# Layer-norm reciprocal square root of the second attention phase moved from the Vector engine to GpSimd, with the normalisation rewritten to use the mean directly

A Trainium2 kernel in raw Bass, reviewed for correctness before it was run.

## The reference

~~~python
import numpy as np
import jax
import jax.numpy as jnp
def _softmax(x, axis=-1):
    return jax.nn.softmax(x, axis=axis)
def _gelu(x):
    return jax.nn.gelu(x, approximate=True)
def _silu(x):
    return jax.nn.silu(x)
def _sigmoid(x):
    return jax.nn.sigmoid(x)
def _layernorm(x, axis=-1, eps=1e-05):
    m = jnp.mean(x, axis=axis, keepdims=True)
    v = jnp.var(x, axis=axis, keepdims=True)
    return (x - m) / jnp.sqrt(v + eps)
def _scatter_add(tgt, idx, src, axis=0):
    return tgt.at[idx].add(src)
def _segment_sum(src, seg, n):
    return jax.ops.segment_sum(src, seg, n)
kernel_name = 'mk_hybrid_d1_jaxref_r8_e7793c'
def setup_inputs(seed: int=0):
    np.random.seed(seed)
    _w = jnp.asarray
    def _L0_attn_a_setup():
        import jax, jax.numpy as jnp
        import numpy as np
        D_MODEL = 128
        D_QK = 128
        NUM_HEADS = 16
        HEAD_DIM = D_QK // NUM_HEADS
        V_DIM = D_MODEL // NUM_HEADS
        B, S = (2, 256)
        key = jax.random.key(seed)
        ks = jax.random.split(key, 9)
        sc = 0.02
        return {'x': jax.random.normal(ks[0], (B, S, D_MODEL), dtype=jnp.float32), 'Wqk': jax.random.normal(ks[1], (D_MODEL, 2 * D_QK), dtype=jnp.float32) * sc, 'bqk': jax.random.normal(ks[2], (2 * D_QK,), dtype=jnp.float32) * sc, 'Wv': jax.random.normal(ks[3], (D_MODEL, D_MODEL), dtype=jnp.float32) * sc, 'bv': jax.random.normal(ks[4], (D_MODEL,), dtype=jnp.float32) * sc, 'Wn': jax.random.normal(ks[5], (D_MODEL, NUM_HEADS), dtype=jnp.float32) * sc, 'bn': jax.random.normal(ks[6], (NUM_HEADS,), dtype=jnp.float32) * sc, 'Wo': jax.random.normal(ks[7], (D_MODEL, D_MODEL), dtype=jnp.float32) * sc, 'bo': jax.random.normal(ks[8], (D_MODEL,), dtype=jnp.float32) * sc}
    _L0_attn_a_in = _L0_attn_a_setup()
    def _L0_attn_b_setup():
        import jax, jax.numpy as jnp
        import numpy as np
        D_MODEL = 128
        N_HEADS = 16
        key = jax.random.key(seed)
        ks = jax.random.split(key, 9)
        B, L, D = (4, 256, D_MODEL)
        s = 1.0 / np.sqrt(D)
        return {'x': jax.random.normal(ks[0], (B, L, D), dtype=jnp.float32), 'wq': jax.random.normal(ks[1], (D, D), dtype=jnp.float32) * s, 'bq': jnp.zeros((D,), dtype=jnp.float32), 'wk': jax.random.normal(ks[2], (D, D), dtype=jnp.float32) * s, 'bk': jnp.zeros((D,), dtype=jnp.float32), 'wv': jax.random.normal(ks[3], (D, D), dtype=jnp.float32) * s, 'bv': jnp.zeros((D,), dtype=jnp.float32), 'wo': jax.random.normal(ks[4], (D, D), dtype=jnp.float32) * s, 'bo': jnp.zeros((D,), dtype=jnp.float32)}
    _L0_attn_b_in = _L0_attn_b_setup()
    def _L0_ffn_setup():
        import math
        import jax, jax.numpy as jnp
        from jax import lax
        import numpy as np
        E = 16
        K = 2
        CF = 1.25
        key = jax.random.key(seed)
        k0, k1, k2, k3, k4 = jax.random.split(key, 5)
        B, S, D, H = (2, 256, 128, 128)
        scale = 0.02
        return {'x': jax.random.normal(k0, (B, S, D), dtype=jnp.float32), 'router_w': jax.random.normal(k1, (D, E), dtype=jnp.float32) * scale, 'gate_w': jax.random.normal(k2, (E, D, H), dtype=jnp.float32) * scale, 'up_w': jax.random.normal(k3, (E, D, H), dtype=jnp.float32) * scale, 'down_w': jax.random.normal(k4, (E, H, D), dtype=jnp.float32) * scale}
    _L0_ffn_in = _L0_ffn_setup()
    _d = {'L0_attn_a_x': _L0_attn_a_in['x'], 'L0_attn_a_Wqk': _L0_attn_a_in['Wqk'], 'L0_attn_a_bqk': _L0_attn_a_in['bqk'], 'L0_attn_a_Wv': _L0_attn_a_in['Wv'], 'L0_attn_a_bv': _L0_attn_a_in['bv'], 'L0_attn_a_Wn': _L0_attn_a_in['Wn'], 'L0_attn_a_bn': _L0_attn_a_in['bn'], 'L0_attn_a_Wo': _L0_attn_a_in['Wo'], 'L0_attn_a_bo': _L0_attn_a_in['bo'], 'L0_attn_b_wq': _L0_attn_b_in['wq'], 'L0_attn_b_bq': _L0_attn_b_in['bq'], 'L0_attn_b_wk': _L0_attn_b_in['wk'], 'L0_attn_b_bk': _L0_attn_b_in['bk'], 'L0_attn_b_wv': _L0_attn_b_in['wv'], 'L0_attn_b_bv': _L0_attn_b_in['bv'], 'L0_attn_b_wo': _L0_attn_b_in['wo'], 'L0_attn_b_bo': _L0_attn_b_in['bo'], 'L0_ffn_router_w': _L0_ffn_in['router_w'], 'L0_ffn_gate_w': _L0_ffn_in['gate_w'], 'L0_ffn_up_w': _L0_ffn_in['up_w'], 'L0_ffn_down_w': _L0_ffn_in['down_w']}
    _x0 = _d['L0_attn_a_x']
    _d['L0_attn_a_x'] = jax.random.normal(jax.random.fold_in(jax.random.key(seed), 1), (16, 512, 128), dtype=_x0.dtype)
    del _x0
    return _d
def reference(L0_attn_a_x, L0_attn_a_Wqk, L0_attn_a_bqk, L0_attn_a_Wv, L0_attn_a_bv, L0_attn_a_Wn, L0_attn_a_bn, L0_attn_a_Wo, L0_attn_a_bo, L0_attn_b_wq, L0_attn_b_bq, L0_attn_b_wk, L0_attn_b_bk, L0_attn_b_wv, L0_attn_b_bv, L0_attn_b_wo, L0_attn_b_bo, L0_ffn_router_w, L0_ffn_gate_w, L0_ffn_up_w, L0_ffn_down_w):
    def _L0_attn_a_ref(x, Wqk, bqk, Wv, bv, Wn, bn, Wo, bo):
        import jax, jax.numpy as jnp
        import numpy as np
        D_MODEL = 128
        D_QK = 128
        NUM_HEADS = 16
        HEAD_DIM = D_QK // NUM_HEADS
        V_DIM = D_MODEL // NUM_HEADS
        B, S = (2, 256)
        b, s, _ = x.shape
        qk = x @ Wqk + bqk
        v = x @ Wv + bv
        n = x @ Wn + bn
        qk = qk.reshape(b, s, 2, NUM_HEADS, HEAD_DIM)
        q, k = (qk[:, :, 0], qk[:, :, 1])
        v = v.reshape(b, s, NUM_HEADS, V_DIM)
        scores = jnp.einsum('bthd,bshd->bhts', q, k)
        mask = jnp.tril(jnp.ones((s, s), dtype=scores.dtype))
        n_exp = jnp.exp(jnp.transpose(n, (0, 2, 1)))
        attn = scores * mask / n_exp[:, :, :, None]
        ctx = jnp.einsum('bhts,bshd->bthd', attn, v)
        ctx = ctx.reshape(b, s, D_MODEL)
        return ctx @ Wo + bo
    def _L0_attn_b_ref(x, wq, bq, wk, bk, wv, bv, wo, bo):
        import jax, jax.numpy as jnp
        import numpy as np
        D_MODEL = 128
        N_HEADS = 16
        B, L, D = x.shape
        H = N_HEADS
        d_k = D // H
        scale = 1.0 / np.sqrt(d_k).astype(np.float32)
        def proj(w, b):
            return (x @ w.T + b).reshape(B, L, H, d_k).transpose(0, 2, 1, 3)
        Q = proj(wq, bq)
        K = proj(wk, bk)
        V = proj(wv, bv)
        scores = jnp.einsum('bhqd,bhkd->bhqk', Q, K) * scale
        u = min(L, max(1, int(np.log(L))))
        top_u = jax.lax.top_k(scores.max(axis=-1), u)[1]
        q_sel = jnp.take_along_axis(Q, top_u[..., None], axis=2)
        attn = jax.nn.softmax(jnp.einsum('bhud,bhkd->bhuk', q_sel, K) * scale, axis=-1)
        ctx = jnp.einsum('bhuk,bhkd->bhud', attn, V)
        bi = jnp.arange(B)[:, None, None]
        hi = jnp.arange(H)[None, :, None]
        padded = jnp.zeros((B, H, L, d_k), dtype=x.dtype).at[bi, hi, top_u].set(ctx)
        out = padded.transpose(0, 2, 1, 3).reshape(B, L, D)
        return out @ wo.T + bo
    def _L0_ffn_ref(x, router_w, gate_w, up_w, down_w):
        import math
        import jax, jax.numpy as jnp
        from jax import lax
        import numpy as np
        E = 16
        K = 2
        CF = 1.25
        B, S, D = x.shape
        xf = x.reshape(-1, D)
        T = B * S
        capacity = max(1, math.ceil(T * K / E * CF))
        Cbuf = K * capacity
        logits = xf @ router_w
        probs = jax.nn.softmax(logits, axis=-1)
        w, idx = lax.top_k(probs, K)
        oh = jax.nn.one_hot(idx, E, dtype=w.dtype)
        rank = jnp.cumsum(oh, axis=0) - oh
        myrank = jnp.sum(rank * oh, axis=-1)
        keep = myrank < capacity
        w = jnp.where(keep, w, 0.0)
        flat_e = idx.reshape(-1)
        flat_w = w.reshape(-1)
        keep_f = keep.reshape(-1)
        tok = jnp.repeat(jnp.arange(T, dtype=jnp.int32), K)
        ohk = jax.nn.one_hot(flat_e, E, dtype=jnp.int32) * keep_f[:, None].astype(jnp.int32)
        pos = jnp.cumsum(ohk, axis=0) - ohk
        slot = jnp.sum(pos * ohk, axis=-1)
        e_idx = jnp.where(keep_f, flat_e, E)
        dispatch = jnp.full((E + 1, Cbuf), T, dtype=jnp.int32).at[e_idx, slot].set(tok)
        wbuf = jnp.zeros((E + 1, Cbuf), dtype=w.dtype).at[e_idx, slot].set(flat_w)
        dispatch = dispatch[:E]
        wbuf = wbuf[:E]
        x_pad = jnp.concatenate([xf, jnp.zeros((1, D), xf.dtype)], axis=0)
        xe = x_pad[dispatch]
        gate = jnp.einsum('ecd,edh->ech', xe, gate_w)
        up = jnp.einsum('ecd,edh->ech', xe, up_w)
        hidden = jax.nn.silu(gate) * up
        out = jnp.einsum('ech,ehd->ecd', hidden, down_w)
        out = out * wbuf[:, :, None]
        combined = jnp.zeros((T + 1, D), dtype=xf.dtype).at[dispatch.reshape(-1)].add(out.reshape(-1, D))
        return combined[:T].reshape(B, S, D)
    x = L0_attn_a_x
    x = x + _L0_attn_a_ref(_layernorm(x, axis=-1), L0_attn_a_Wqk, L0_attn_a_bqk, L0_attn_a_Wv, L0_attn_a_bv, L0_attn_a_Wn, L0_attn_a_bn, L0_attn_a_Wo, L0_attn_a_bo)
    x = x + _L0_ffn_ref(_layernorm(x, axis=-1), L0_ffn_router_w, L0_ffn_gate_w, L0_ffn_up_w, L0_ffn_down_w)
    x = x + _L0_attn_b_ref(_layernorm(x, axis=-1), L0_attn_b_wq, L0_attn_b_bq, L0_attn_b_wk, L0_attn_b_bk, L0_attn_b_wv, L0_attn_b_bv, L0_attn_b_wo, L0_attn_b_bo)
    x = x + _L0_ffn_ref(_layernorm(x, axis=-1), L0_ffn_router_w, L0_ffn_gate_w, L0_ffn_up_w, L0_ffn_down_w)
    return x
_drawn_inputs = setup_inputs
def setup_inputs(seed=0):
    import zlib
    import numpy as np
    out = dict(_drawn_inputs(seed))
    spreads = {'L0_attn_b_bq': (0.0, 0.609),
     'L0_attn_b_bk': (0.0, 0.601),
     'L0_attn_b_bv': (0.0, 0.743),
     'L0_attn_b_bo': (0.0, 0.1)}
    factors = {'L0_attn_a_bn': 8.0,
     'L0_attn_a_bo': 2.681,
     'L0_ffn_router_w': 8.0,
     'L0_ffn_gate_w': 8.0,
     'L0_ffn_up_w': 8.0,
     'L0_ffn_down_w': 8.0}
    for name, (base, spread) in spreads.items():
        noise = np.random.default_rng([zlib.crc32(name.encode()), seed]).standard_normal(out[name].shape)
        drawn = base * np.exp(spread * noise) if base else spread * noise
        out[name] = jnp.asarray(drawn.astype(out[name].dtype))
    for name, factor in factors.items():
        out[name] = (out[name] * factor).astype(out[name].dtype)
    return out
~~~

## The kernel before

This version passed the check below.

Parts that the change does not touch are left out, as marked.

~~~python
from contextlib import ExitStack
import concourse.bass as bass
from concourse import mybir
F32 = mybir.dt.float32
BF16 = mybir.dt.bfloat16
I32 = mybir.dt.int32
U32 = mybir.dt.uint32
ALU = mybir.AluOpType
ACT = mybir.ActivationFunctionType
AX = mybir.AxisListType
P = 128
D = 128
H = 16
DH = D // H
GH = 4
NG = H // GH
E = 16
K = 2
B = 16
SEQ = 512
TB = SEQ // P
T = B * SEQ
NT = T // P
CAP = -(-T * K * 5 // (E * 4))
UT = 2
UR = UT * P
SPAN = K * CAP + UR
GU = 2
GT = GU * UT
NX = 4
HALFB = B // 2
FIRST = (0, HALFB, 0, HALFB)
LAST = (HALFB, B, HALFB, B)
END = (HALFB, B, B + HALFB, 2 * B)
UNITS = -(-(HALFB * SEQ * K // UR + E - 1) // (GU * NX)) * GU * NX
GRP = UNITS // GU
DUMMY = E * SPAN
UNSENT = DUMMY + UR
ZROW = UNITS * UR
MID = B // 2
TOPU = 6
QG = P // NG
UA = TB * NG
RING = 3
PAIRS = TB * H // 2
HALF = SEQ // 2
LOWEST = -3.0e38
SLOTU = 8
EPS = 1e-5
SCALE = float(DH) ** -0.5
CALLS = B + 3
LNMAX = -(-K * CAP // UR)
def build(nc, w, out):
    ctx = ExitStack()
    with ctx:
        def sb(name, shape, dt=F32):
            return ctx.enter_context(nc.sbuf_tensor(name, shape, dt))
        def pb(name):
            return ctx.enter_context(nc.psum_tensor(name, [P, 512], F32))
        def sem(name):
            return ctx.enter_context(nc.semaphore(name))
        dispA = nc.dram_tensor("dispA", [DUMMY + UR, D], F32).ap()
        dispB = nc.dram_tensor("dispB", [DUMMY + UR, D], F32).ap()
        disp = (dispA, dispB)
        ybufA = nc.dram_tensor("ybufA", [ZROW + P, D], F32).ap()
        ybufB = nc.dram_tensor("ybufB", [ZROW + P, D], F32).ap()
# ... lines 67 to 194 left out
        VSTEP = D + DH
        stm = [sb(f"stm{c}", [P, D]) for c in range(TB - 1)]
        ctxT = sb("ctxT", [P, SEQ])
        smax = [sb(f"smax{h}", [P, TB, H]) for h in range(2)]
        mT = sb("mT", [H, SEQ])
        m8 = sb("m8", [H, SLOTU])
        m8i = sb("m8i", [H, SLOTU], U32)
        m8f = sb("m8f", [H, SLOTU])
        idg = sb("idg", [H, H, SLOTU])
        idc = sb("idc", [P, 1])
        qsel = sb("qsel", [P, P])
        amax = sb("amax", [P, 1])
        aneg = sb("aneg", [P, 1])
        asum = sb("asum", [P, 1])
        ainv = sb("ainv", [P, 1])
        cxm = sb("cxm", [P, P])
        cwo = sb("cwo", [P, D])
        pair = [ctx.enter_context(nc.psum_tensor(f"pair{i}", [P, 2, 512], F32)) for i in range(RING)]
        bank = [pb(f"bank{i}") for i in range(2)] + [pair[i // 2][:, i % 2, :] for i in range(2 * RING)]
        names = ("w_in w_in2 vm_zero consts1 consts2 consts3 headof_done qbias_done ms0 ms1 wnr x_in0 x_in1 bias_added " + " ".join(f"{k}_{n}" for k in ("att", "ffn") for n in "xn_ready tp_done xT_ready".split()) + " stats moments rs rstd_ready "
                 ""
                 "x1_ready logits_done lmax_done lsub_done lexp_done lsum_done linv_done top_done topi_done topf_done oneh_done "
                 "rank_done rkoh_done rk_done ohnew_done ohsum_done keep_done sbase_done soff_done sval_done sgo_done slots_ready "
                 "w_ready sent0 sent1 counts_done tb table_done tables zeroed stored_all "
                 "xe_in0 xe_in1 xe_tp xeT_ready unit_w_ready gu_done silu_done hid_done y_done y_ready xe_in2 xe_in3 y_out0 y_out1 "
                 "slg_ready got0 got1 comb0 combined "
                 "n_done q_done k_done kv_done einv_ready qT_ready turns_ready kT_ready lefts past_done stats2 unit_w_act tok_ready vm_ready pv_done sc_done pT_ready state_done stm_ready ctxT_ready o_done "
                 "bproj_done qm_ready bkT_ready selrow_done xsel_done att_scaled ffn_scaled xselq_ready xctx_done xctx_ready bsc_done relu_done bmax_done kdiff_done vbias_done vout_done voutb_done mT_done mTs_done m8_done m8i_done m8f_done idg_done "
                 "idx_done idc_done sel_done qsel_done qsel_ready att_done amax_done aneg_done aexp_done aeT_done aeT_ready cx_done cx_ready "
                 "cw_done ainv_done cw_ready bo_done x_out settled xnf_free fetched")
        s = {n: sem(n) for n in names.split()}
        block = ctx.enter_context(nc.Block())
        def tiles_of(b):
            return bass.ds(b * TB, TB)
        x_b = w["x"].rearrange("b (t p) d -> b p t d", p=P)
        out_b = out.rearrange("b (t p) d -> b p t d", p=P)
        WLOADS = 20
        def settle(eng):
            eng.sem_inc(s["settled"], 1)
        AHEAD = 16
        def each_batch(eng, body):
            body(0, 0, 0, last=False)
            with eng.Fori(0, B // 2 - 2) as i:
                body(2 * i + 1, i, 1)
                body(2 * i + 2, i + 1, 0)
            body(B - 3, B // 2 - 2, 1)
            body(B - 2, B // 2 - 1, 0, fetch=False)
            body(B - 1, B // 2 - 1, 1, next=False, fetch=False)
        def each_batch_b(eng, body):
            body(0, 0, 0, last=False, before=False)
# ... lines 245 to 273 left out
        def _(sp):
            for h in range(2):
                sp.sem_inc(s[f"y_out{h}"], AHEAD)
            for dst, src in ((a_wq[:, :], w["a_Wqk"][:, 0:D]), (a_wk[:, :], w["a_Wqk"][:, D:2 * D]),
# ... lines 278 to 285 left out
                             (rt_w[:, :], w["f_router"])):
                sp.dma_start(dst, src).then_inc(s["w_in"], 16)
            for h in range(2):
                sp.dma_start(xs[:, tiles_of(h), :], x_b[h]).then_inc(s[f"x_in{h}"], 16)
            def x_ahead(i, h):
                sp.wait_ge(s[f"x_in{h}"], (i + 1) * 16)
                sp.dma_start(xs[:, tiles_of(2 * i + 2 + h), :], x_b[2 * i + 2 + h]).then_inc(s[f"x_in{h}"], 16)
            for h in range(2):
                x_ahead(0, h)
            for dst, src in ((f_w[:, :, 0:D], w["f_gate"].rearrange("e d h -> d e h")),
# ... lines 296 to 302 left out
                             (b_bo[:, :], w["b_bo"].rearrange("(a n) -> a n", a=1).to_broadcast([P, D]))):
                sp.dma_start(dst, src).then_inc(s["w_in2"], 16)
            with sp.Fori(1, B // 2 - 1) as i:
                for h in range(2):
                    x_ahead(i, h)
            sp.wait_ge(s["consts1"], 1)
            for area in disp:
                sp.dma_start(area[DUMMY:DUMMY + UR, :].rearrange("(p a) d -> p (a d)", a=UT), zeros[:, :]).then_inc(s["zeroed"], 16)
            for y in ybuf:
                sp.dma_start(y[ZROW:ZROW + P, :], zeros[:, 0:D]).then_inc(s["zeroed"], 16)
            for e in range(E):
                sp.wait_ge(s["sc_done"], e // 2 * UA + e % 2 * (UA // 2) + 1)
                sp.dma_start(dispB[e * SPAN:(e + 1) * SPAN, :].rearrange("(p a x) d -> p a (x d)", p=P, x=UT),
                             zeros[:, :].unsqueeze(1).to_broadcast([P, SPAN // UR, UT * D])).then_inc(s["zeroed"], 16)
            def load(seg, g):
                r = g % NX
# ... lines 319 to 360 left out
            for i in range(B):
                sp.wait_ge(s["combined"], i + 1 + B)
                sp.dma_start(out_b[i], xs[:, tiles_of(i), :]).then_inc(s["x_out"], 16)
            sp.wait_ge(s["x_out"], 16 * B)
        @block.gpsimd
        def _(pool):
# ... lines 367 to 369 left out
            pool.memset(onesb[:, :], 1.0)
            pool.memset(zeros[:, :], 0.0).then_inc(s["consts1"], 1)
            pool.memset(block8[:, :], 1.0)
            pool.memset(causal[:, :], 1.0)
# ... lines 374 to 376 left out
            pool.memset(ohsum[:, :], 0.0)
            pool.memset(vmyg[:, :], 0.0).then_inc(s["vm_zero"], 1)
            pool.memset(m8f[:, :], -1.0)
            for k in range(K):
                pool.memset(ksign[:, :, k], 2.0 * k - 1.0)
                pool.memset(kbase[:, :, k], float(CAP - 1 + k - UNSENT)).then_inc(s["ms0"], 1)
            pool.wait_ge(s["ms0"], K)
            pool.affine_select(out=ident[:, :], in_=ident[:, :], compare_op=ALU.not_equal, fill=1.0, base=0,
                               pattern=[[-1, P]], channel_multiplier=1)
# ... lines 386 to 394 left out
            pool.affine_select(out=bv, in_=bv, compare_op=ALU.is_ge, fill=0.0, base=0,
                               pattern=[[-DH, H], [0, DH]], channel_multiplier=1).then_inc(s["ms1"], 1)
            pool.wait_ge(s["ms1"], 1)
            pool.affine_select(out=bv, in_=bv, compare_op=ALU.is_ge, fill=0.0, base=DH - 1,
                               pattern=[[DH, H], [0, DH]], channel_multiplier=-1)
# ... lines 400 to 406 left out
            iota(mstep[:, :], 0, [[UR, LNMAX]], 0)
            iota(ebase[:, :], CAP, [[SPAN, E]], 0).then_inc(s["consts2"], 1)
            def send(g, i, h):
                pool.wait_ge(s["slots_ready"], g + 1)
# ... lines 411 to 419 left out
            def places(b, g, h):
                cols = slice(b * TB * K, (b + 1) * TB * K)
                pool.wait_ge(s["rk_done"], g + 2)
                if second(g):
                    pool.wait_ge(s["lefts"], 2 * nth_second(g) + 2)
                    pool.tensor_tensor(past_cap[:, :, :], rank[:, :, :], left[:, :, :], ALU.subtract).then_inc(s["past_done"], 1)
                    pool.wait_ge(s["past_done"], nth_second(g) + 1)
                    pool.tensor_scalar(keep[:, :, :], past_cap[:, :, :], 0.0, None, ALU.is_lt)
# ... lines 428 to 453 left out
            def add_bias(b, g, row):
                pool.wait_ge(s["att_xn_ready"], g + 1)
                xb = xs[:, tiles_of(b), :]
                pool.tensor_tensor(xb, xb, row[:, :].unsqueeze(1).to_broadcast([P, TB, D]), ALU.add).then_inc(s["bias_added"], 1)
            pool.wait_ge(s["w_in"], 16 * 13)
            def copies(seg, g):
                at = seg * GRP + g
                if g == 0:
                    pool.wait_ge(s["tables"], 2 * (seg + 1))
                    pool.wait_ge(s["w_in2"], 16 * 11)
                if at >= NX:
                    pool.wait_ge(s["y_done"], at - NX + 1)
# ... lines 466 to 469 left out
            def masked_v(b, h, c, first=False):
# ... lines 471 to 475 left out
                src = toks[h][:, c, D:2 * D].rearrange("p (g j d) -> p j g d", g=NG, j=GH)
                pool.tensor_copy(dst, src).then_inc(s["vm_ready"], 1)
            def attention_a(b, u, h, last=True, next=True, fetch=True, before=True):
                if last:
# ... lines 480 to 488 left out
                if before:
                    places(b - 2, b - 2, h)
            pool.wait_ge(s["vm_zero"], 1)
            for c in range(TB):
                masked_v(0, 0, c, True)
# ... lines 494 to 500 left out
                for h in range(2):
                    pool.wait_ge(s[f"y_out{h}"], AHEAD + 16 * (seg + 1) * GRP // 2)
            for g in range(NX):
                copies(1, g)
            stored(0)
            fetch(0, 0)
            fetch(1, 1)
            for h in range(2):
                sent(B // 2 - 1, h)
            def selected_rows(b):
                pool.wait_ge(s["idc_done"], b + 1)
                pool.tensor_scalar(sel[:, :], tokrow[:, :], idc[:, 0:1], None, ALU.is_equal).then_inc(s["selrow_done"], 1)
            def key_differences(n, k):
                pool.wait_ge(s["bkT_ready"], n + 1)
                pool.tensor_tensor(kTs[k][:, SEQ:], kTs[k][:, 0:HALF], kTs[k][:, HALF:SEQ], ALU.subtract).then_inc(s["kdiff_done"], 1)
            def normed(b, n, dst, kind, q, call):
                pool.wait_ge(s["rstd_ready"], call + 1)
                at = slice(q * TB, q * TB + TB)
                pool.tensor_tensor(dst[:, :, :], xs[:, tiles_of(b), :], rstd[:, at].unsqueeze(2).to_broadcast([P, TB, D]),
                                   ALU.mult).then_inc(s[kind + "_scaled"], 1)
                pool.wait_ge(s[kind + "_scaled"], n - B + 1)
                pool.tensor_tensor(dst[:, :, :], dst[:, :, :], nmr[:, at].unsqueeze(2).to_broadcast([P, TB, D]),
                                   ALU.add).then_inc(s[kind + "_xn_ready"], 1)
            def body(b, u, h, x, last=True, next=True, fetch_=True, before=True):
                if not next:
                    for g in range(NX):
                        copies(2, g)
                if fetch_:
                    if b + 2 == HALFB:
                        stored(1)
                    fetch(b + 2, h)
                if last:
                    selected_rows(b - 1)
                if next:
                    key_differences(b + 1, 1 - h)
                add_bias(b, b + B, b_bo)
                if before:
                    places(b - 2, b - 2 + B, h)
                    send(b - 2 + B, u - 1 + B // 2, h)
                    sent(u - 1 + B // 2, h)
                if last:
                    normed(b - 1, b - 1 + B, xnf[1 - h], "ffn", 0, b + 2 + CALLS)
                if fetch_:
                    normed(b + 2, b + 2 + B, xnb[(x + 2) % 4], "att", int(last), b + 2 + CALLS)
            normed(0, B, xnb[0], "att", 0, CALLS)
            normed(1, B + 1, xnb[1], "att", 0, CALLS + 1)
            key_differences(0, 0)
            each_four(pool, lambda b, u, h, x, last=True, next=True, fetch=True, before=True: body(b, u, h, x, last, next, fetch, before))
            selected_rows(B - 1)
            places(B - 2, 2 * B - 2, 0)
            send(2 * B - 2, B - 1, 0)
            normed(B - 1, 2 * B - 1, xnf[1], "ffn", 0, B + 2 + CALLS)
            places(B - 1, 2 * B - 1, 1)
            send(2 * B - 1, B - 1, 1)
            for g in range(NX):
                copies(3, g)
            stored(2)
            fetch(B, 0)
            fetch(B + 1, 1)
# ... lines 560 to 564 left out
        def _(act):
            act.wait_ge(s["w_in"], 16 * 13)
            act.activation(a_wnr[:, :].rearrange("p (h d) -> p h d", h=H),
                           a_wn[:, :].unsqueeze(2).to_broadcast([P, H, DH]), ACT.Copy).then_inc(s["wnr"], 1)
            act.activation(cols[:, 2:3], cols[:, 5:6], ACT.Copy, scale=-1.0).then_inc(s["wnr"], 1)
            act.wait_ge(s["wnr"], 2)
            def turned(n, kind, dst, src=bank[0]):
                act.wait_ge(s[kind + "_tp_done"], n + 1)
                act.activation(dst[:, :], src[:, :], ACT.Copy).then_inc(s[kind + "_xT_ready"], 1)
            def apply_norm(b, n, dst, kind, q, call):
                act.wait_ge(s["rstd_ready"], call + 1)
                if kind == "ffn":
                    act.wait_ge(s["xnf_free"], n + 1)
                for j in range(TB):
                    at = q * TB + j
                    last = act.activation(dst[:, j, :], xs[:, b * TB + j, :], ACT.Identity, bias=nmr[:, at:at + 1],
                                          scale=rstd[:, at:at + 1])
                last.then_inc(s[kind + "_xn_ready"], 1)
            def route_exp(g):
                act.wait_ge(s["lsub_done"], g + 1)
                act.activation(lexp[:, :, :], lsub[:, :, :], ACT.Exp).then_inc(s["lexp_done"], 1)
            act.wait_ge(s["consts3"], 1)
            def log_scale(b):
                act.wait_ge(s["n_done"], b + 1)
# ... lines 589 to 621 left out
            context_a(B - 1)
            def experts(seg, pieces=None):
                base, G = seg * GRP, GRP
                def xT(g):
# ... lines 626 to 647 left out
            def chain_a(g):
# ... lines 649 to 652 left out
                if g == 5:
                    route_exp(B - 1)
            act.wait_ge(s["w_in2"], 16 * 11)
            experts(0, chain_a)
            def masked_q(n, k, turns=range(GH)):
# ... lines 658 to 710 left out
            def start_b(g):
                if g == 2:
                    act.wait_ge(s["qbias_done"], 1)
                    act.wait_ge(s["vout_done"], 1)
                    act.activation(voutb[:, :], bank[1][:, 0:D], ACT.Copy).then_inc(s["voutb_done"], 1)
# ... lines 716 to 746 left out
        def _(dve):
            dve.sem_inc(s["y_ready"], 1)
            dve.sem_inc(s["rk_done"], 1)
            dve.wait_ge(s["consts2"], 1)
            dve.tensor_reduce(headof[:, :], headpos[:, :, :], AX.X, ALU.add).then_inc(s["headof_done"], 1)
            dve.wait_ge(s["headof_done"], 1)
            dve.tensor_reduce(inturn[:, :], headof[:, :].rearrange("p (g j) -> p j g", j=GH), AX.X,
                              ALU.add).then_inc(s["consts3"], 1)
            dve.wait_ge(s["consts3"], 1)
            dve.wait_ge(s["w_in"], 16 * 13)
            def batch_stats(q, b):
                for j in range(TB):
                    last = dve.bn_stats(st[:, q * TB + j, :], xs[:, b * TB + j, :])
                return last
            def row_stats(call, batches):
                for q, b in enumerate(batches):
                    last = batch_stats(q, b)
                last.then_inc(s["stats"], 1)
            def row_aggregates(call, W):
                dve.wait_ge(s["stats"], call + 1)
                for j in range(W):
                    last = dve.bn_aggr(mv[:, j, :], st[:, j, :])
                last.then_inc(s["moments"], 1)
            def row_moments(call, W):
                row_aggregates(call, W)
                first_guess(call, W)
            def first_guess(call, W):
                dve.wait_ge(s["moments"], call + 1)
                dve.tensor_scalar(lnv[:, 0:W], mv[:, 0:W, 1], EPS, None, ALU.add).then_inc(s["rs"], 1)
                dve.tensor_scalar(lnh[:, 0:W], mv[:, 0:W, 1], EPS, -0.5, ALU.add, ALU.mult)
                dve.wait_ge(s["rs"], call * 11 + 1)
                dve.tensor_scalar(lny[0][:, 0:W].bitcast(I32), lnv[:, 0:W].bitcast(I32), -0.5, float(0x5f3759df),
                                  ALU.mult, ALU.add).then_inc(s["rs"], 1)
            def newton(call, W, steps):
                for r in steps:
                    y, z = lny[r % 2], (lny[1 - r % 2] if r < 2 else rstd)
                    dve.wait_ge(s["rs"], call * 11 + 2 + 3 * r)
                    dve.tensor_tensor(lnt[:, 0:W], y[:, 0:W], y[:, 0:W], ALU.mult).then_inc(s["rs"], 1)
                    dve.wait_ge(s["rs"], call * 11 + 3 + 3 * r)
                    dve.tensor_tensor(lnu[:, 0:W], lnt[:, 0:W], lnh[:, 0:W], ALU.mult).then_inc(s["rs"], 1)
                    dve.wait_ge(s["rs"], call * 11 + 4 + 3 * r)
                    dve.scalar_tensor_tensor(out=z[:, 0:W], in0=lnu[:, 0:W], scalar=1.5, in1=y[:, 0:W],
                                             op0=ALU.add, op1=ALU.mult).then_inc(s["rs"], 1)
            def row_shift(call, W):
                dve.wait_ge(s["rs"], call * 11 + 11)
                dve.scalar_tensor_tensor(out=nmr[:, 0:W], in0=mv[:, 0:W, 0], scalar=-1.0, in1=rstd[:, 0:W],
                                         op0=ALU.mult, op1=ALU.mult).then_inc(s["rstd_ready"], 1)
            def norm(call, *batches, parts=range(5)):
                W = len(batches) * TB
                if 0 in parts:
                    row_stats(call, batches)
                if 1 in parts:
                    row_moments(call, W)
                if 2 in parts:
                    newton(call, W, (0,))
                if 3 in parts:
                    newton(call, W, (1,))
                if 4 in parts:
                    newton(call, W, (2,))
                    row_shift(call, W)
            def route_max(g, at):
                lg = at[:, 0:TB * E].rearrange("p (t e) -> p t e", e=E)
                dve.wait_ge(s["logits_done"], g + 1)
                dve.tensor_reduce(lmax[:, :], lg, AX.X, ALU.max).then_inc(s["lmax_done"], 1)
                dve.wait_ge(s["lmax_done"], g + 1)
                dve.tensor_tensor(lsub[:, :, :], lg, lmax[:, :].unsqueeze(2).to_broadcast([P, TB, E]),
                                  ALU.subtract).then_inc(s["lsub_done"], 1)
            def route_best(g):
                dve.wait_ge(s["lexp_done"], g + 1)
# ... lines 816 to 838 left out
            def route_counts(g):
# ... lines 840 to 844 left out
                if second(g):
                    dve.tensor_tensor(leftoh[:, :, :].rearrange("p (t k) e -> p t k e", k=K), oneh[:, :, :, :],
                                      capleft[:, :, :].unsqueeze(1).to_broadcast([P, TB, K, E]), ALU.mult).then_inc(s["lefts"], 1)
                    dve.wait_ge(s["lefts"], 2 * nth_second(g) + 1)
                    dve.tensor_reduce(left[:, :, :].rearrange("p t k -> p (t k)"), leftoh[:, :, :], AX.X,
# ... lines 850 to 855 left out
            def route_ranks(g, at):
# ... lines 857 to 862 left out
                dve.tensor_reduce(rank[:, :, :].rearrange("p t k -> p (t k)"), rkoh[:, :, :], AX.X, ALU.add).then_inc(s["rk_done"], 1)
            dve.wait_ge(s["w_in"], 16 * 13)
            def scaled_q(b, h):
                dve.wait_ge(s["einv_ready"], b + 1)
# ... lines 867 to 869 left out
            def k_and_v(b, h, half):
                dve.wait_ge(s["kv_done"], 2 * b + half + 1)
                dve.tensor_tensor(toks[h][:, 2 * half:2 * half + 2, :], bank[3][:, :].rearrange("p (t n) -> p t n", t=2),
                                  a_kvb[:, :].unsqueeze(1).to_broadcast([P, 2, 2 * D]), ALU.add).then_inc(s["tok_ready"], 1)
            def masked_scores(b, n, first):
                if not (first and n < 2 * NG):
                    dve.wait_ge(s["pv_done"], b * UA + n - 2 * NG + 1)
                dve.wait_ge(s["sc_done"], b * UA + n + 1)
                dve.tensor_tensor(pT[n % (2 * NG)][:, :, :], bank[4 + n % 4].rearrange("p (j t) -> p j t", j=GH),
                                  causal[:, :].unsqueeze(1).to_broadcast([P, GH, P]), ALU.mult).then_inc(s["pT_ready"], 1)
            def masked_state(b, c):
                dve.wait_ge(s["state_done"], b * (TB - 1) + c + 1)
                dve.tensor_tensor(stm[c][:, :].rearrange("p (h d) -> p h d", h=H),
                                  bank[2][:, 0:D].rearrange("p (h d) -> p h d", h=H),
                                  headof[:, :].unsqueeze(2).to_broadcast([P, H, DH]), ALU.mult).then_inc(s["stm_ready"], 1)
            def residual_a(b):
                dve.wait_ge(s["bias_added"], b + 1)
                dve.wait_ge(s["o_done"], b + 1)
                xb = xs[:, tiles_of(b), :]
                dve.tensor_tensor(xb, xb, bank[0][:, :].rearrange("p (t d) -> p t d", t=TB), ALU.add).then_inc(s["x1_ready"], 1)
                dve.wait_ge(s["x1_ready"], b + 1)
            def attention_a(b, u, h, last=True, next=True, fetch=True, before=True):
                call = b + 2
                W = TB * (int(last) + int(fetch))
                if fetch:
                    dve.wait_ge(s[f"x_in{h}"], 16 * (u + 2))
                    fresh = batch_stats(int(last), b + 2)
                    if not last:
                        fresh.then_inc(s["stats"], 1)
                for g in range(NG):
                    masked_scores(b, g, not last)
# ... lines 901 to 915 left out
                if last:
                    batch_stats(0, b - 1).then_inc(s["stats"], 1)
                if before:
                    route_ranks(b - 2, bank[0])
# ... lines 920 to 985 left out
            def table_slots(seg, part=range(3)):
# ... lines 987 to 996 left out
                if 2 in part:
# ... lines 998 to 1002 left out
                    link(dve.tensor_scalar(slots[:, cols], shift[:, cols], float(ZROW), None, ALU.add))
            dve.wait_ge(s["x_in0"], 16)
            norm(0, 0)
            scaled_q(0, 0)
            for half in range(2):
                k_and_v(0, 0, half)
            dve.wait_ge(s["x_in1"], 16)
            norm(1, 1)
            each_batch_b(dve, attention_a)
            def experts(seg, pieces=None):
                base, G = seg * GRP, GRP
                def hidden(g):
# ... lines 1015 to 1046 left out
            def chain_a(g):
                b = B - 1
                if g == 0:
                    residual_a(b)
                    batch_stats(0, b).then_inc(s["stats"], 1)
                    route_best(b - 1)
                    route_which(b - 1)
# ... lines 1054 to 1081 left out
                if g == 15:
                    indices(0, 0)
                    indices(1, 1)
                    dve.wait_ge(s["w_in2"], 16 * 11)
                    dve.tensor_scalar(qbias[:, :], inturn[:, :], cols[:, 3:4], None, ALU.mult).then_inc(s["qbias_done"], 1)
                    dve.tensor_scalar(vbias[:, :], block8[:, :], cols[:, 6:7], None, ALU.mult).then_inc(s["vbias_done"], 1)
                if 16 <= g < 19:
                    table_slots(1, (g - 16,))
            def start_b(g):
# ... lines 1091 to 1107 left out
                if g == 14:
                    dve.wait_ge(s["att_xn_ready"], B + 1)
                    norm(CALLS + 1, 1, parts=(4,))
            experts(0, chain_a)
# ... lines 1112 to 1120 left out
            def top_queries(b):
                dve.wait_ge(s["mTs_done"], b + 1)
                dve.max(m8[:, :], mT[:, :]).then_inc(s["m8_done"], 1)
                dve.wait_ge(s["m8_done"], b + 1)
                dve.max_index(m8i[:, :], m8[:, :], mT[:, :]).then_inc(s["m8i_done"], 1)
# ... lines 1126 to 1130 left out
            def selections(b):
                dve.wait_ge(s["idx_done"], b + 1)
                dve.tensor_copy(idc[:, :], bank[1][:, P:P + 1]).then_inc(s["idc_done"], 1)
                dve.tensor_tensor(selT[:, :, :], bank[1][:, 0:P].unsqueeze(1).to_broadcast([P, TB, P]),
                                  tokcol[:, :].unsqueeze(2).to_broadcast([P, TB, P]), ALU.is_equal).then_inc(s["sel_done"], 1)
            def selected_q(b):
                dve.wait_ge(s["qsel_done"], b + 1)
# ... lines 1138 to 1141 left out
            def selected_max(b):
                dve.wait_ge(s["att_done"], b + 1)
                dve.tensor_reduce(amax[:, :], bank[1][:, :], AX.X, ALU.max).then_inc(s["amax_done"], 1)
                dve.wait_ge(s["amax_done"], b + 1)
                dve.tensor_scalar(aneg[:, :], amax[:, :], -SCALE, None, ALU.mult).then_inc(s["aneg_done"], 1)
            def context(b):
                dve.wait_ge(s["aexp_done"], b + 1)
                dve.reciprocal(ainv[:, :], asum[:, :]).then_inc(s["ainv_done"], 1)
                dve.wait_ge(s["cx_done"], b + 1)
                dve.tensor_tensor(cxm[:, :], bank[1][:, 0:P], block8[:, :], ALU.mult).then_inc(s["cx_ready"], 1)
            def context_out(b):
                dve.wait_ge(s["cw_done"], b + 1)
                dve.wait_ge(s["ainv_done"], b + 1)
                dve.scalar_tensor_tensor(out=cwo[:, :], in0=bank[1][:, 0:D], scalar=ainv[:, 0:1], in1=voutb[:, :],
                                         op0=ALU.mult, op1=ALU.add).then_inc(s["cw_ready"], 1)
            def residual(b):
                dve.wait_ge(s["bias_added"], b + B + 1)
                dve.wait_ge(s["bo_done"], b + 1)
                xb = xs[:, tiles_of(b), :]
                dve.tensor_tensor(xb, xb, bank[1][:, :].rearrange("p (t d) -> p t d", t=TB), ALU.add).then_inc(s["x1_ready"], 1)
                dve.wait_ge(s["x1_ready"], b + B + 1)
            def body(b, u, h, x, last=True, next=True, fetch=True, before=True):
                for n in range(PAIRS):
                    largest(b, h, n)
                    if last and n == 0:
                        last_newton(b - 1)
                    if fetch and n == 1:
                        indices(b + 2, h)
                    if b == MID + 1 and n == 30:
                        table_counts(2, bank[0])
                    if b == MID + 2 and n == 1:
                        table_starts(2)
                    if b == MID + 2 and n == 2:
                        table_rows(2)
                    if b == MID + 2 and n == 30:
                        table_copy(2, bank[0])
                    if last and n == 4:
                        top_queries(b - 1)
                    if before and n == 7:
                        route_max(b - 2 + B, bank[1])
                    if last and n == 9:
                        selections(b - 1)
                    if before and n == 10:
                        route_best(b - 2 + B)
# ... lines 1186 to 1198 left out
                        route_ranks(b - 2 + B, bank[0])
                    if last and n == 23:
                        context(b - 1)
                    if last and n == 25:
                        context_out(b - 1)
                    if fetch and n in (20, 24):
                        fetched_stats(b, n == 24)
                    if fetch and n == 26:
                        fetched_aggregates(b)
                    if last and n == 27:
                        residual(b - 1)
                    if last and n == 28:
                        batch_stats(0, b - 1).then_inc(s["stats"], 1)
                    if n == 29:
                        call = b + 2 + CALLS
                        if last:
                            row_aggregates(call, TB)
                        first_guess(call, norm_width(b))
                    if n in (30, 31):
                        newton(b + 2 + CALLS, norm_width(b), (n - 30,))
                if not next:
                    last_newton(b)
            def norm_width(b):
                return TB * ((b > 0) + (b + 2 < B))
            def last_newton(b):
                if b + 1 < B:
                    dve.wait_ge(s["att_xn_ready"], min(b + B + 2, 2 * B))
                if b > 1:
                    dve.wait_ge(s["ffn_xn_ready"], b + B - 1)
                newton(b + 2 + CALLS, norm_width(b), (2,))
                row_shift(b + 2 + CALLS, norm_width(b))
            def fetched_stats(b, second):
                q = TB * (b > 0)
                if not second:
                    dve.wait_ge(s["combined"], b + 3)
                for j in ((2, 3) if second else (0, 1)):
                    last = dve.bn_stats(st[:, q + j, :], xs[:, (b + 2) * TB + j, :])
                if second:
                    last.then_inc(s["stats2" if b else "stats"], 1)
            def fetched_aggregates(b):
                q = TB * (b > 0)
                if b:
                    dve.wait_ge(s["stats2"], b)
                else:
                    dve.wait_ge(s["stats"], CALLS + 3)
                for j in range(TB):
                    last = dve.bn_aggr(mv[:, q + j, :], st[:, q + j, :])
                if not b:
                    last.then_inc(s["moments"], 1)
            each_four(dve, body)
            def pieces(g):
                b = B - 1
                if g == 0:
                    top_queries(b)
                if g == 1:
                    selections(b)
                if g == 2:
                    route_max(b - 1 + B, bank[0])
                if g == 3:
                    selected_q(b)
# ... lines 1259 to 1300 left out
            EARLY = (GRP - 4) // 3
# ... lines 1302 to 1311 left out
        def _(pe):
            def turn(n, kind, src, dst=bank[0]):
                pe.wait_ge(s[kind + "_xn_ready"], n + 1)
                for j in range(TB):
                    last = pe.transpose(dst[:, j * P:(j + 1) * P], src[:, j, :], ident[:, :])
                last.then_inc(s[kind + "_tp_done"], 1)
            def logits(g, lg):
                pe.wait_ge(s["ffn_xT_ready"], g + 1)
# ... lines 1320 to 1322 left out
            def ranks(g, lg):
                pe.wait_ge(s["oneh_done"], g + 1)
                KE = K * E
# ... lines 1326 to 1332 left out
                pe.matmul(rk, before[:, :], oneh[:, :, :, :].rearrange("p t k e -> p (t k e)"), start=False,
                          stop=True).then_inc(s["rank_done"], 1)
            pe.wait_ge(s["consts3"], 1)
            pe.wait_ge(s["wnr"], 1)
            pe.wait_ge(s["w_in"], 16 * 13)
            def project_n(b):
                pe.wait_ge(s["att_xT_ready"], b + 1)
# ... lines 1340 to 1456 left out
            values(B - 1, 1, TB - 1)
            def experts(seg, pieces=None):
                base, G = seg * GRP, GRP
                if seg == 0:
# ... lines 1461 to 1693 left out
_NAMES = {"x": "L0_attn_a_x", "a_Wv": "L0_attn_a_Wv", "a_bv": "L0_attn_a_bv",
# ... lines 1695 to 1698 left out
_TURNED = {"b_wqT": "L0_attn_b_wq", "b_wkT": "L0_attn_b_wk", "b_wvT": "L0_attn_b_wv", "b_woT": "L0_attn_b_wo"}
def kernel(**inputs):
# ... lines 1701 to 1708 left out
    w = {n: nc.dram_tensor("in_" + n, a.shape, mybir.dt.from_np(a.dtype), kind="ExternalInput").ap() for n, a in arrays.items()}
    out = nc.dram_tensor("out", (B, SEQ, D), F32, kind="ExternalOutput").ap()
# ... lines 1711 to 1714 left out
~~~

## The change

The change takes the three Newton steps for `rstd` off the Vector engine in the second attention phase, where that engine is busy with `largest` and the routing work. The Vector engine keeps the statistics and the first guess, and GpSimd runs the steps just before its `normed` calls, counted on a new semaphore `rs_pool`. `normed` now subtracts the mean read from `mv` and multiplies by `rstd`, so no `nmr` is needed for these calls. `rs_before` accounts for calls that raise `rs` by two instead of eleven, and waits on `att_xn_ready` and `ffn_xn_ready` move to the places where `mv` is rewritten.

~~~diff
--- before.py
+++ after.py
@@ -210,9 +210,9 @@
         cxm = sb("cxm", [P, P])
         cwo = sb("cwo", [P, D])
         pair = [ctx.enter_context(nc.psum_tensor(f"pair{i}", [P, 2, 512], F32)) for i in range(RING)]
         bank = [pb(f"bank{i}") for i in range(2)] + [pair[i // 2][:, i % 2, :] for i in range(2 * RING)]
-        names = ("w_in w_in2 vm_zero consts1 consts2 consts3 headof_done qbias_done ms0 ms1 wnr x_in0 x_in1 bias_added " + " ".join(f"{k}_{n}" for k in ("att", "ffn") for n in "xn_ready tp_done xT_ready".split()) + " stats moments rs rstd_ready "
+        names = ("w_in w_in2 vm_zero consts1 consts2 consts3 headof_done qbias_done ms0 ms1 wnr x_in0 x_in1 bias_added " + " ".join(f"{k}_{n}" for k in ("att", "ffn") for n in "xn_ready tp_done xT_ready".split()) + " stats moments rs rs_pool rstd_ready "
                  ""
                  "x1_ready logits_done lmax_done lsub_done lexp_done lsum_done linv_done top_done topi_done topf_done oneh_done "
                  "rank_done rkoh_done rk_done ohnew_done ohsum_done keep_done sbase_done soff_done sval_done sgo_done slots_ready "
                  "w_ready sent0 sent1 counts_done tb table_done tables zeroed stored_all "
@@ -222,8 +222,10 @@
                  "bproj_done qm_ready bkT_ready selrow_done xsel_done att_scaled ffn_scaled xselq_ready xctx_done xctx_ready bsc_done relu_done bmax_done kdiff_done vbias_done vout_done voutb_done mT_done mTs_done m8_done m8i_done m8f_done idg_done "
                  "idx_done idc_done sel_done qsel_done qsel_ready att_done amax_done aneg_done aexp_done aeT_done aeT_ready cx_done cx_ready "
                  "cw_done ainv_done cw_ready bo_done x_out settled xnf_free fetched")
         s = {n: sem(n) for n in names.split()}
+        def rs_before(call):
+            return 11 * min(call, CALLS + 2) + 2 * max(call - CALLS - 2, 0)
         block = ctx.enter_context(nc.Block())
         def tiles_of(b):
             return bass.ds(b * TB, TB)
         x_b = w["x"].rearrange("b (t p) d -> b p t d", p=P)
@@ -515,13 +517,28 @@
                 pool.tensor_tensor(kTs[k][:, SEQ:], kTs[k][:, 0:HALF], kTs[k][:, HALF:SEQ], ALU.subtract).then_inc(s["kdiff_done"], 1)
             def normed(b, n, dst, kind, q, call):
                 pool.wait_ge(s["rstd_ready"], call + 1)
                 at = slice(q * TB, q * TB + TB)
-                pool.tensor_tensor(dst[:, :, :], xs[:, tiles_of(b), :], rstd[:, at].unsqueeze(2).to_broadcast([P, TB, D]),
-                                   ALU.mult).then_inc(s[kind + "_scaled"], 1)
+                pool.tensor_tensor(dst[:, :, :], xs[:, tiles_of(b), :], mv[:, at, 0:1].to_broadcast([P, TB, D]),
+                                   ALU.subtract).then_inc(s[kind + "_scaled"], 1)
                 pool.wait_ge(s[kind + "_scaled"], n - B + 1)
-                pool.tensor_tensor(dst[:, :, :], dst[:, :, :], nmr[:, at].unsqueeze(2).to_broadcast([P, TB, D]),
-                                   ALU.add).then_inc(s[kind + "_xn_ready"], 1)
+                pool.tensor_tensor(dst[:, :, :], dst[:, :, :], rstd[:, at].unsqueeze(2).to_broadcast([P, TB, D]),
+                                   ALU.mult).then_inc(s[kind + "_xn_ready"], 1)
+            def newton(call, W):
+                at = 11 * (call - CALLS - 2)
+                pool.wait_ge(s["rs"], rs_before(call) + 2)
+                for r in range(3):
+                    y, z = lny[r % 2], (lny[1 - r % 2] if r < 2 else rstd)
+                    if r:
+                        pool.wait_ge(s["rs_pool"], at + 4 * r)
+                    pool.tensor_tensor(lnt[:, 0:W], y[:, 0:W], y[:, 0:W], ALU.mult).then_inc(s["rs_pool"], 1)
+                    pool.wait_ge(s["rs_pool"], at + 4 * r + 1)
+                    pool.tensor_tensor(lnu[:, 0:W], lnt[:, 0:W], lnh[:, 0:W], ALU.mult).then_inc(s["rs_pool"], 1)
+                    pool.wait_ge(s["rs_pool"], at + 4 * r + 2)
+                    pool.tensor_scalar(lnt[:, 0:W], lnu[:, 0:W], 1.5, None, ALU.add).then_inc(s["rs_pool"], 1)
+                    pool.wait_ge(s["rs_pool"], at + 4 * r + 3)
+                    last = pool.tensor_tensor(z[:, 0:W], lnt[:, 0:W], y[:, 0:W], ALU.mult)
+                    last.then_inc(s["rs_pool" if r < 2 else "rstd_ready"], 1)
             def body(b, u, h, x, last=True, next=True, fetch_=True, before=True):
                 if not next:
                     for g in range(NX):
                         copies(2, g)
@@ -537,8 +554,9 @@
                 if before:
                     places(b - 2, b - 2 + B, h)
                     send(b - 2 + B, u - 1 + B // 2, h)
                     sent(u - 1 + B // 2, h)
+                newton(b + 2 + CALLS, TB * (last + fetch_))
                 if last:
                     normed(b - 1, b - 1 + B, xnf[1 - h], "ffn", 0, b + 2 + CALLS)
                 if fetch_:
                     normed(b + 2, b + 2 + B, xnb[(x + 2) % 4], "att", int(last), b + 2 + CALLS)
@@ -763,8 +781,11 @@
                     last = batch_stats(q, b)
                 last.then_inc(s["stats"], 1)
             def row_aggregates(call, W):
                 dve.wait_ge(s["stats"], call + 1)
+                if call > CALLS + 1:
+                    dve.wait_ge(s["att_xn_ready"], min(call - CALLS + B, 2 * B))
+                    dve.wait_ge(s["ffn_xn_ready"], call - CALLS + B - 3)
                 for j in range(W):
                     last = dve.bn_aggr(mv[:, j, :], st[:, j, :])
                 last.then_inc(s["moments"], 1)
             def row_moments(call, W):
@@ -773,23 +794,23 @@
             def first_guess(call, W):
                 dve.wait_ge(s["moments"], call + 1)
                 dve.tensor_scalar(lnv[:, 0:W], mv[:, 0:W, 1], EPS, None, ALU.add).then_inc(s["rs"], 1)
                 dve.tensor_scalar(lnh[:, 0:W], mv[:, 0:W, 1], EPS, -0.5, ALU.add, ALU.mult)
-                dve.wait_ge(s["rs"], call * 11 + 1)
+                dve.wait_ge(s["rs"], rs_before(call) + 1)
                 dve.tensor_scalar(lny[0][:, 0:W].bitcast(I32), lnv[:, 0:W].bitcast(I32), -0.5, float(0x5f3759df),
                                   ALU.mult, ALU.add).then_inc(s["rs"], 1)
             def newton(call, W, steps):
                 for r in steps:
                     y, z = lny[r % 2], (lny[1 - r % 2] if r < 2 else rstd)
-                    dve.wait_ge(s["rs"], call * 11 + 2 + 3 * r)
+                    dve.wait_ge(s["rs"], rs_before(call) + 2 + 3 * r)
                     dve.tensor_tensor(lnt[:, 0:W], y[:, 0:W], y[:, 0:W], ALU.mult).then_inc(s["rs"], 1)
-                    dve.wait_ge(s["rs"], call * 11 + 3 + 3 * r)
+                    dve.wait_ge(s["rs"], rs_before(call) + 3 + 3 * r)
                     dve.tensor_tensor(lnu[:, 0:W], lnt[:, 0:W], lnh[:, 0:W], ALU.mult).then_inc(s["rs"], 1)
-                    dve.wait_ge(s["rs"], call * 11 + 4 + 3 * r)
+                    dve.wait_ge(s["rs"], rs_before(call) + 4 + 3 * r)
                     dve.scalar_tensor_tensor(out=z[:, 0:W], in0=lnu[:, 0:W], scalar=1.5, in1=y[:, 0:W],
                                              op0=ALU.add, op1=ALU.mult).then_inc(s["rs"], 1)
             def row_shift(call, W):
-                dve.wait_ge(s["rs"], call * 11 + 11)
+                dve.wait_ge(s["rs"], rs_before(call) + 11)
                 dve.scalar_tensor_tensor(out=nmr[:, 0:W], in0=mv[:, 0:W, 0], scalar=-1.0, in1=rstd[:, 0:W],
                                          op0=ALU.mult, op1=ALU.mult).then_inc(s["rstd_ready"], 1)
             def norm(call, *batches, parts=range(5)):
                 W = len(batches) * TB
@@ -1162,10 +1183,8 @@
                 dve.wait_ge(s["x1_ready"], b + B + 1)
             def body(b, u, h, x, last=True, next=True, fetch=True, before=True):
                 for n in range(PAIRS):
                     largest(b, h, n)
-                    if last and n == 0:
-                        last_newton(b - 1)
                     if fetch and n == 1:
                         indices(b + 2, h)
                     if b == MID + 1 and n == 30:
                         table_counts(2, bank[0])
@@ -1213,21 +1232,10 @@
                         call = b + 2 + CALLS
                         if last:
                             row_aggregates(call, TB)
                         first_guess(call, norm_width(b))
-                    if n in (30, 31):
-                        newton(b + 2 + CALLS, norm_width(b), (n - 30,))
-                if not next:
-                    last_newton(b)
             def norm_width(b):
                 return TB * ((b > 0) + (b + 2 < B))
-            def last_newton(b):
-                if b + 1 < B:
-                    dve.wait_ge(s["att_xn_ready"], min(b + B + 2, 2 * B))
-                if b > 1:
-                    dve.wait_ge(s["ffn_xn_ready"], b + B - 1)
-                newton(b + 2 + CALLS, norm_width(b), (2,))
-                row_shift(b + 2 + CALLS, norm_width(b))
             def fetched_stats(b, second):
                 q = TB * (b > 0)
                 if not second:
                     dve.wait_ge(s["combined"], b + 3)
@@ -1236,8 +1244,10 @@
                 if second:
                     last.then_inc(s["stats2" if b else "stats"], 1)
             def fetched_aggregates(b):
                 q = TB * (b > 0)
+                dve.wait_ge(s["att_xn_ready"], b + B + 2)
+                dve.wait_ge(s["ffn_xn_ready"], b + B - 1)
                 if b:
                     dve.wait_ge(s["stats2"], b)
                 else:
                     dve.wait_ge(s["stats"], CALLS + 3)
~~~

## The check

The check is the build for the chip, then a run in the instruction-level simulator with its race detector on. The run must end, and the outputs must be finite and agree with the reference within bounds. The ways it can end:

A. it passes
B. a data race: two accesses to the same memory (SBUF, PSUM or DRAM) that nothing orders, a PSUM bank conflict among them
C. a semaphore race: a wait that different increments can meet, or an increment or clear that is not ordered with a wait and can change what the wait sees
D. deadlock or hang: instructions wait on each other for ever, whether the build finds the cycle, the simulator stops, or the run times out
E. NaN or inf turns up in an output or on the way
F. wrong values: finite, but they differ from the reference by more than the check allows
G. a read of memory that was never written or still holds another tile's data, or an access out of bounds
H. the build refuses the kernel: no space, an operand or instruction that the hardware rules do not allow, or a check of the builder such as low-precision accumulation
I. the chip stops the program with an error

## The review, before the run

**`mv`, the new shared buffer.** Before the change only the Vector engine touched `mv`; other engines saw `rstd` and `nmr`. Now GpSimd reads `mv[:, at, 0:1]` in `normed`, so every `bn_aggr` into `mv` must follow the previous call's `normed`.

- Steady state: `fetched_aggregates(b)` waits for `att_xn_ready` ≥ b+B+2 and `ffn_xn_ready` ≥ b+B-1. GpSimd's `body(b-1)` raises exactly these with `normed(b+1, b+1+B)` and `normed(b-2, b-2+B)`. `row_aggregates` asks for the same values, capped at 2B. Safe.
- b = 0: it waits for B+2, which `normed(1, B+1, ...)` supplies. Safe.
- Final call, CALLS+18: it waits for 2B and 2B-1, both supplied. Safe.
- Calls CALLS and CALLS+1: both use columns 0:TB (`q` is 0 in both `normed` calls). `normed(0, B, xnb[0], "att", 0, CALLS)` reads `mv[:, 0:4, 0]` after `rstd_ready` reaches CALLS+1. The Vector engine then runs `norm(CALLS + 1, 1, ...)`, whose part 1 rewrites `mv[:, 0:4]`.
 - The guard is `if call > CALLS + 1:`, so call CALLS+1 gets no wait. The formula would have given `att_xn_ready` ≥ B+1, the value needed.
 - The only visible wait is in `start_b` at `g == 14`, directly before `parts=(4,)`. That was enough when only `rstd` and `nmr` were shared.
 - Parts 0 to 3 lie in hidden lines ahead of that wait. Unless a PE chain through the expert groups happens to order them, the GpSimd read and the Vector write are unordered.
 - Timing probably keeps the values right, since an expert group likely separates them. The race detector looks at order.

**Newton scratch.**
- `lny`, `lnh`: the first guess publishes with `rs`, and GpSimd waits `rs_before(call) + 2`. `lnh` precedes the incrementing `lny` instruction on the same engine.
- Reuse in the next body follows `row_aggregates`' waits.
- `lnt`, `lnu`, `lny[1]` and `rstd` are private to GpSimd from CALLS+2 until the final call, which is ordered behind `ffn_xn_ready` 2B-1.

**Counts.**
- `rs`: 21 calls of 11, then 2 for each of 16 calls. `rs_before(CALLS+18)` = 231+32 = 263, and the last Vector call continues from there.
- `rs_pool`: 4+4+3 = 11 per call, matching `at = 11 * (call - CALLS - 2)`; the last wait is at+11. Every dependent GpSimd step has a wait, which the Trainium skill's "GPSIMD Engine Reference" requires across its cores.
- `rstd_ready`: still one per call, from GpSimd or from `row_shift`.
- Semaphores: about 140 names, under the 256 on the core, of which some are reserved.

**Deadlock.** GpSimd now waits for n = 29 of Vector `body(b)` instead of n = 0 of `body(b+1)`, which is earlier. The Vector engine's wait at n = 26 needs GpSimd `body(b-1)`, which needs only Vector `body(b-1)`. `residual(b-1)` at n = 27 should already depend on `selected_rows(b-1)` in GpSimd `body(b)`. No cycle found.

**Other buffers.** `xnf` and `xnb` may be rewritten slightly earlier. `sent`, `rk_done` and the Vector engine's `residual(b-1)` at n = 27 still come before the new start.

**Symbolic trips.** `rs_before` uses `min`/`max`, and `row_aggregates` compares `call`. A `Fori` index in `each_batch_b` would break these. `if second(g)` and the slice in `places` suggest that loop has Python integers, but its body is hidden.

**Shapes and numerics.** `mv[:, at, 0:1]` is [P, TB, 1] and broadcasts to [P, TB, D]. W = `TB * (last + fetch_)` equals `norm_width`. (x − mean)·rstd is the same function, and the Newton formula is unchanged.

Least trusted: `if call > CALLS + 1:` against the `mv` read of call CALLS.

A 27%, B 57%, C 2%, D 5%, E 1%, F 2%, G 1%, H 5%, I 0%

Forecast: B

## The result

The version failed with a data race.

~~~text
RaceCondition: Single-core race (core 0)
WRITE(mv) without proper synchronization with prior op READ(mv) which is Pool instruction #411, but this WRITE is only synchronized with Pool instructions through #394.
Prior Instruction I-4981 :  PL TensorTensor wait:S[rstd_ready]>=20 out=[dt.float32@xna_set:[[512, 128], [1, 512]]] in=[dt.float32@xs_set:[[8192, 128], [1, 512]], dt.float32@mv_set:[[16, 128], [2, 4], [0, 128]]] op=AluOpType.subtract  update:S[att_scaled]++1
Current Instruction I-16015 : DVE BNStatsAggregate wait:S[stats]>=21 out=[dt.float32@mv_set:[[16, 128], [1, 2]]] in=[dt.float32@st_set:[[48, 128], [1, 6]]] 
~~~

## The repair

A later version passed the same check. Against the failing version:

~~~diff
--- before.py
+++ after.py
@@ -776,19 +776,19 @@
                 for j in range(TB):
                     last = dve.bn_stats(st[:, q * TB + j, :], xs[:, b * TB + j, :])
                 return last
             def row_stats(call, batches):
                 for q, b in enumerate(batches):
                     last = batch_stats(q, b)
                 last.then_inc(s["stats"], 1)
             def row_aggregates(call, W):
                 dve.wait_ge(s["stats"], call + 1)
-                if call > CALLS + 1:
+                if call > CALLS:
                     dve.wait_ge(s["att_xn_ready"], min(call - CALLS + B, 2 * B))
                     dve.wait_ge(s["ffn_xn_ready"], call - CALLS + B - 3)
                 for j in range(W):
                     last = dve.bn_aggr(mv[:, j, :], st[:, j, :])
                 last.then_inc(s["moments"], 1)
             def row_moments(call, W):
                 row_aggregates(call, W)
                 first_guess(call, W)
             def first_guess(call, W):
~~~

## Why

The fault lies between two lines of the change. `normed` on GpSimd now reads the means directly, through `mv[:, at, 0:1].to_broadcast([P, TB, D])`. The new guard on the Vector engine's rewrite of `mv` begins with `if call > CALLS + 1:`, which leaves out one call that needs it.

`CALLS = B + 3` is 19. The prior instruction in the message waits for `rstd_ready` ≥ 20, which is `call + 1` for call 19, that is CALLS. It subtracts and raises `att_scaled`, so it is the first instruction of `normed(0, B, xnb[0], "att", 0, CALLS)`. Its pattern `[2, 4], [0, 128]` steps over four rows of `mv` and repeats each mean across the 128 columns.

The current instruction is a `BNStatsAggregate` that waits for `stats` ≥ 21. In `row_aggregates` that wait is `call + 1`, so the call is 20, CALLS+1. The test is 20 > 20, which is false, so no wait on GpSimd is emitted there. Both calls have four columns starting at 0: `q` is 0 in the `normed` call, and `norm(CALLS + 1, 1, ...)` has a single batch. The aggregates of call 20 therefore overwrite the rows that GpSimd may still be reading for call 19.

Other waits had ordered the Vector engine behind GpSimd only up to instruction #394; the read is #411. The surviving line `dve.wait_ge(s["att_xn_ready"], B + 1)` at `g == 14` stands just before `parts=(4,)`. It protects `rstd`, and before the change also `nmr`, both of which that part writes. The aggregation belongs to part 1 and comes earlier. In the version before, the only layer-norm statistics that `normed` on GpSimd read were `rstd` and `nmr`, so that position was sufficient.

The repair changes one condition to `if call > CALLS:`. For call 20 the first wait becomes `min(20 - 19 + 16, 32)` = 17 on `att_xn_ready`, which is B+1. That value comes from the second instruction of `normed(0, B, ...)`, which itself waits for `att_scaled` ≥ 1, raised by the subtract. The read of `mv` is thus complete before the aggregate may write. This cures the race with a real order of events, and does not merely silence the check.

The second wait, `ffn_xn_ready` ≥ 20 − 19 + 16 − 3 = 14, arrives with the same condition and plays no part in the reported pair. Call 21 (CALLS+2) and later calls were already guarded in `row_aggregates` or `fetched_aggregates`. Call 19 stays unguarded, and no GpSimd read of `mv` precedes it in the printed code.

Not settled: which hidden line gave the order through #394, where exactly part 1 of `norm(CALLS + 1, ...)` stands, and whether the values would have come out wrong in this schedule.

## On a chip

Harm is possible on a chip: the Trainium skill's "Trainium Architecture — The Big Picture" says engines run in parallel and are ordered only by semaphores, so the aggregate could replace batch 0's means while GpSimd still reads them, and tokens of batch 0 read after that would have batch 1's means subtracted. Whether the two actually overlap in time on a chip is not shown.

## The review in hindsight

The review was right, and it named both the pair and the call. The deciding step was to treat `mv` as a newly shared buffer and to check its guard for each call, not only for the steady state: "The guard is `if call > CALLS + 1:`, so call CALLS+1 gets no wait." It then supplied the missing value, `att_xn_ready` ≥ B+1, which is the wait that the repaired condition emits.

It also saw why the existing wait at `g == 14` was too late: that wait precedes part 4, while part 1 rewrites `mv`. It left open that a chain through PE in the lines left out might order the two. That was a fair reservation, and the tool message closed it by showing order only through #394.

## What to carry to other kernels

When a consumer on another engine starts to read a producer's intermediate buffer, list every later write of that buffer and find the wait that puts each write behind the read. A wait that guarded the old shared buffers may stand after the new buffer is already rewritten. Work out guards such as `call > N` with numbers for the first calls of a phase, because the steady-state trips can all be safe while the call at the boundary has no wait.
